# A change to a kernel

A Trainium2 kernel in Tile for eight cores. Each change is traced through the code before it is run; then its result is given, and at the end why.

## The inputs

From the reference program:

~~~python
kernel_name = 'mk_xattn_ffn_d1_seqx_r4_7411a9'
~~~

The reference program's inputs, by name, type and shape, before any split over the cores:

~~~text
x: bfloat16 [2, 512, 256]
ctx_1024: bfloat16 [2, 1024, 256]
L0_xattn_cos: bfloat16 [1024, 32]
L0_xattn_sin: bfloat16 [1024, 32]
L0_xattn_ln_lat_g: bfloat16 [256]
L0_xattn_ln_lat_b: bfloat16 [256]
L0_xattn_ln_ctx_g: bfloat16 [256]
L0_xattn_ln_ctx_b: bfloat16 [256]
L0_xattn_Wq: bfloat16 [256, 1024]
L0_xattn_Wkv: bfloat16 [256, 2048]
L0_xattn_Wo: bfloat16 [1024, 256]
L0_xattn_bo: bfloat16 [256]
L0_ffn_wg: bfloat16 [256, 8]
L0_ffn_W: bfloat16 [8, 256, 256]
L0_ffn_b: bfloat16 [8, 256]
~~~

## The kernel

This version passes the check below. Lines that stand in the diff are not repeated here, as marked.

~~~python
import numpy as np
import concourse.bass as bass
from concourse import mybir
from concourse.masks import make_identity
BF = mybir.dt.bfloat16
F32 = mybir.dt.float32
# ... lines 7 to 18 stand in the diff
E_HI = float(np.exp(np.float64(11.0 + SHIFT)))
E_LO = float(np.exp(np.float64(-11.0 + SHIFT)))
SCALE = 0.125
# ... lines 22 to 390 stand in the diff
                wo_mm(1)
                t.matmul(x1[:, 0:D], ones_row[:], bo_sb[:], start=False, stop=True)
                wu = big("wu2")
                warm(wu[:, 512:1024], 6)
                st2 = cp.tile([128, 6], F32, name="st2")
                mv2 = cp.tile([128, 2], F32, name="mv2")
                ln2 = cp.tile([128, 1], F32, name="ln2")
                rs2 = cp.tile([128, 1], F32, name="rs2")
                h_sb = cp.tile([128, D], BF, name="h_sb")
                x1s = cp.tile([128, D], F32, name="x1s")
                hT = cp.tile([128, 2, 128], BF, name="hT")
                v.bn_stats(st2[:], x1[:, 0:D])
                v.bn_aggr(mv2[:], st2[:])
                s.activation(ln2[:], mv2[:, 1:2], AF.Ln, bias=eps_c[:, 0:1])
                s.activation(rs2[:], ln2[:], AF.Exp, scale=-0.5)
                v.tensor_scalar(h_sb[:], x1[:, 0:D], mv2[:, 0:1], rs2[:], op0=OP.subtract, op1=OP.mult)
                s.copy(x1s[:], x1[:, 0:D])
                tp = one("htp", BF)
                for k in range(2):
                    t.transpose(tp[:, k * 128:(k + 1) * 128], h_sb[:, k * 128:(k + 1) * 128], ident[:])
                v.tensor_copy(hT[:].rearrange("p k n -> p (k n)"), tp[:, 0:256])
                lg = wu
                for k in range(2):
                    t.matmul(lg[:, 0:NE], hT[:, k], wg_sb[:, k], start=k == 0, stop=k == 1)
                ysb = cp.tile([128, NE * D], BF, name="ysb")
                for c in range(4):
                    for k in range(2):
                        t.matmul(ys[c // 2][:, (c % 2) * 512:(c % 2 + 1) * 512], hT[:, k], weT[:, k, c * 512:(c + 1) * 512], start=False, stop=k == 1)
                m8 = cp.tile([128, 8], F32, name="m8")
                i8 = cp.tile([128, 8], U32, name="i8")
                nm = cp.tile([128, 1], F32, name="nm")
                esum = cp.tile([128, 1], F32, name="esum")
                ej = cp.tile([128, NE], F32, name="ej")
                gate = cp.tile([128, 1], F32, name="gate")
                ohf = cp.tile([128, NE], F32, name="ohf")
                ohg = cp.tile([128, NE], F32, name="ohg")
                dg = cp.tile([128, NE, 128], BF, name="dg")
# ... lines 428 to 435 stand in the diff
                for e in range(NE):
                    v.tensor_scalar(dg[:, e], ident[:], ohf[:, e:e + 1], None, op0=OP.mult)
                for c in range(4):
                    sl = slice(c * 512, (c + 1) * 512)
                    if c == 2:
                        v.tensor_copy(ysb[:, sl], ys[c // 2][:, (c % 2) * 512:(c % 2 + 1) * 512])
                    else:
                        s.copy(ysb[:, sl], ys[c // 2][:, (c % 2) * 512:(c % 2 + 1) * 512])
                v.reciprocal(gate[:], esum[:])
                v.tensor_scalar(ohg[:], ohf[:], gate[:], None, op0=OP.mult)
                yo = one("yo")
                for e in range(NE):
                    t.matmul(yo[:, 0:D], dg[:, e], ysb[:, e * D:(e + 1) * D], start=e == 0, stop=e == NE - 1)
                loc = one("loc")
                t.matmul(loc[:, 0:NE], Lm[:], ohb[:], start=True, stop=False)
                for c in range(8):
                    t.matmul(loc[:, 0:NE], pm[:, c], oh_all[:, c], start=False, stop=c == 7)
                kj = cp.tile([128, NE], F32, name="kj")
# ... lines 454 to 463 stand in the diff
~~~

## The check

Each version is built for the chip and then run in the instruction-level simulator with its race detector on. The run must end, and the outputs must be finite and agree with the reference within bounds. A version can fail by a data race, a semaphore race, a deadlock, NaN or inf, wrong values, a read of memory that it has not written, or a refusal by the build. The simulator fills memory that was never written with NaN and refuses most reads of bytes that still belong to an earlier tile. Tile gives a tile its slot at its first write; tiles of one tag take their slots in the order in which the code first writes them, while other ready work may be reordered; a deadlock over slots is found when the kernel is built.

## Change 1, to the kernel above

~~~diff
--- before.py
+++ after.py
@@ -7,12 +7,8 @@
 U32 = mybir.dt.uint32
 AF = mybir.ActivationFunctionType
 OP = mybir.AluOpType
-AX = mybir.AxisListType
 ET = mybir.EngineType
 HD = 64
-HPC = 4
-N = 512
-S = 1024
 D = 256
 EPS = 1e-5
 SHIFT = -50.0
@@ -22,369 +18,331 @@
 NE = 8
 CAP = 128.0
 GROUPS = [list(range(8))]
+ALL = ("core_a", "core_b", "hbm")
 def input_shard_spec():
     return {
-        "ctx_1024": ("core_a", None, None),
-        "L0_xattn_Wq": (None, ("core_b", "hbm")),
+        "x": ("core_a", ("core_b", "hbm"), None),
+        "ctx_1024": ("core_a", ("core_b", "hbm"), None),
+        "L0_xattn_Wq": (None, ALL),
     }
 def kernel(tc, ins, outs):
     nc = tc.nc
     v, s, g, t, sy = nc.vector, nc.scalar, nc.gpsimd, nc.tensor, nc.sync
     out = outs[0]
-    x = ins["x"]
-    ctx = ins["ctx_1024"]
     Wkv = ins["L0_xattn_Wkv"]
     with tc.sbuf_pool(name="c", bufs=1) as cp, tc.sbuf_pool(name="w", bufs=2) as wp, \
             tc.psum_pool(name="ps", bufs=1) as pp:
         def big(name):
             return pp.tile([128, 1024], F32, name=name, tag="big", bufs=3)
+        def bigb(name):
+            return pp.tile([128, 2048], BF, name=name, tag="big", bufs=3)
         def one(name, dt=F32):
             return pp.tile([128, 512 if dt == F32 else 1024], dt, name=name, tag="one", bufs=2)
-        ctx_sb = cp.tile([128, 8, D], BF, name="ctx_sb")
-        x_sb = cp.tile([128, 4, D], BF, name="x_sb")
-        wk_sb = cp.tile([128, 2, 256], BF, name="wk_sb")
-        wv_sb = cp.tile([128, 2, 256], BF, name="wv_sb")
-        wq_sb = cp.tile([128, 2, 256], BF, name="wq_sb")
-        cs_sb = cp.tile([128, 2, 8, 32], BF, name="cs_sb")
+        x_sb = cp.tile([128, D], BF, name="x_sb")
+        ctx_sb = cp.tile([128, 2, D], BF, name="ctx_sb")
+        wk_sb = cp.tile([128, 2, 128], BF, name="wk_sb")
+        wv_sb = cp.tile([128, 2, 128], BF, name="wv_sb")
+        wq_sb = cp.tile([128, 2, 128], BF, name="wq_sb")
+        cs_sb = cp.tile([128, 2, 4, 2, 32], BF, name="cs_sb")
         gbr = cp.tile([8, 128], BF, name="gbr")
-        xo_sb = cp.tile([128, D], BF, name="xo_sb")
         wo_sb = cp.tile([128, 8, D], BF, name="wo_sb")
+        we_sb = [cp.tile([128, 4, 2, D], BF, name=f"we_sb{i}") for i in range(2)]
         weT = cp.tile([128, 2, NE * D], BF, name="weT")
         wg_sb = cp.tile([128, 2, NE], BF, name="wg_sb")
         bo_sb = cp.tile([1, D], BF, name="bo_sb")
         be_sb = cp.tile([1, NE * D], BF, name="be_sb")
         pid = sy.partition_id()
-        ctx_v = ctx[0, :, :].rearrange("(p t) d -> p t d", t=8)
-        s.dma_start(out=ctx_sb[:, 0:4], in_=ctx_v[:, 0:4])
+        s.dma_start(out=x_sb[:], in_=ins["x"][0, :, :])
+        s.dma_start(out=ctx_sb[:], in_=ins["ctx_1024"][0, :, :].rearrange("(p t) d -> p t d", t=2))
         s.preload_act_table_set("natural_log_exp_and_others")
-        s.dma_start(out=cs_sb[:, 0], in_=ins["L0_xattn_cos"][:, :].rearrange("(p t) c -> p t c", t=8))
-        s.dma_start(out=cs_sb[:, 1], in_=ins["L0_xattn_sin"][:, :].rearrange("(p t) c -> p t c", t=8))
-        s.dma_start(out=wq_sb[:], in_=ins["L0_xattn_Wq"][:, :].rearrange("(k p) c -> p k c", p=128))
-        s.dma_start(out=ctx_sb[:, 4:8], in_=ctx_v[:, 4:8])
-        xb = x[bass.ds(pid // 4, 1), :, :]
-        sy.dma_start(out=x_sb[:], in_=xb.rearrange("b (j p) d -> p (b j) d", p=128))
+        for a, nm in enumerate(("L0_xattn_cos", "L0_xattn_sin")):
+            s.dma_start(out=cs_sb[:, a], in_=ins[nm][:, :].rearrange("(g p t) c -> p g t c", g=4, t=2))
         wkv_v = Wkv[:, :].rearrange("(k p) c -> p k c", p=128)
-        off = (pid % 4) * 256
-        sy.dma_start(out=wk_sb[:], in_=wkv_v[:, :, bass.ds(off, 256)])
-        sy.dma_start(out=wv_sb[:], in_=wkv_v[:, :, bass.ds(off + 1024, 256)])
+        sy.dma_start(out=wk_sb[:], in_=wkv_v[:, :, bass.ds(pid * 128, 128)])
+        sy.dma_start(out=wq_sb[:], in_=ins["L0_xattn_Wq"][:, :].rearrange("(k p) c -> p k c", p=128))
+        sy.dma_start(out=wv_sb[:], in_=wkv_v[:, :, bass.ds(pid * 128 + 1024, 128)])
+        we_v = ins["L0_ffn_W"][:, :, :].rearrange("e (q p) h -> p e q h", p=128)
+        sy.dma_start(out=we_sb[0][:], in_=we_v[:, 0:4])
         for i, nm in enumerate(("L0_xattn_ln_lat_g", "L0_xattn_ln_lat_b", "L0_xattn_ln_ctx_g", "L0_xattn_ln_ctx_b")):
             g.dma_start(out=gbr[2 * i:2 * i + 2, :], in_=ins[nm][:].rearrange("(k p) -> k p", p=128))
-        for b in range(2):
-            sy.dma_start(out=xo_sb[b * 64:(b + 1) * 64, :], in_=x[b, bass.ds(pid * 64, 64), :])
-        sy.dma_start(out=wo_sb[:], in_=ins["L0_xattn_Wo"][:, :].rearrange("(k p) d -> p k d", p=128))
         sy.dma_start(out=wg_sb[:], in_=ins["L0_ffn_wg"][:, :].rearrange("(k p) e -> p k e", p=128))
         sy.dma_start(out=bo_sb[:], in_=ins["L0_xattn_bo"][:].rearrange("(o d) -> o d", o=1))
         sy.dma_start(out=be_sb[:], in_=ins["L0_ffn_b"][:, :].rearrange("(o e) d -> o (e d)", o=1))
-        we_v = ins["L0_ffn_W"][:, :, :].rearrange("e f h -> (e f) h")
-        for k in range(2):
-            sy.dma_start_transpose(out=weT[:, k], in_=we_v[:, k * 128:(k + 1) * 128])
+        def late_loads():
+            sy.dma_start(out=wo_sb[:], in_=ins["L0_xattn_Wo"][:, :].rearrange("(k p) d -> p k d", p=128))
+            sy.dma_start(out=we_sb[1][:], in_=we_v[:, 4:8])
         ident = cp.tile([128, 128], BF, name="ident")
-        make_identity(nc, ident[:])
         ones_row = cp.tile([1, 128], BF, name="ones_row")
-        v.memset(ones_row[:], 1.0)
         eps_c = cp.tile([128, 2], F32, name="eps_c")
-        v.memset(eps_c[:, 0:1], EPS)
-        v.memset(eps_c[:, 1:2], EPS * EPS)
-        va = cp.tile([128, 8, HPC, HD + 1], BF, name="va")
-        v.memset(va[:, :, :, HD:HD + 1], 1.0)
-        wsw = cp.tile([128, 2, HPC, HD], BF, name="wsw")
-        wk4 = wk_sb[:].rearrange("p k (h c) -> p k h c", h=HPC)
-        csx = cp.tile([128, 8, 2, 4, 32], BF, name="csx")
-        def cs_build(eng, a, half):
-            sl = slice(half * 4, half * 4 + 4)
-            src = cs_sb[:, a, sl].unsqueeze(2).to_broadcast([128, 4, 4, 32])
-            if eng is s:
-                s.copy(csx[:, sl, a], src)
-            else:
-                eng.tensor_copy(csx[:, sl, a], src)
-        cs_build(g, 0, 1)
-        cs_build(g, 1, 1)
-        g.tensor_copy(wsw[:, :, :, 32:64], wk4[:, :, :, 0:32])
-        g.tensor_scalar(wsw[:, :, :, 0:32], wk4[:, :, :, 32:64], -1.0, None, op0=OP.mult)
+        va = [cp.tile([128, 8, 2, HD + 1], BF, name=f"va{b}") for b in range(2)]
+        zw = cp.tile([128, 512], BF, name="zw")
+        wsw = cp.tile([128, 2, 2, HD], BF, name="wsw")
+        csx = cp.tile([128, 2, 2, 4, 4, 32], BF, name="csx")
+        cT = [cp.tile([128, 2, 512], BF, name=f"cT{i}") for i in range(2)]
         iota_e = cp.tile([128, NE], F32, name="iota_e")
         Lm = cp.tile([128, 128], BF, name="Lm")
         pmt = cp.tile([128, 16, 128], BF, name="pmt")
         pm = cp.tile([128, 8, 128], BF, name="pm")
-        g.iota(iota_e[:], pattern=[[1, NE]], base=0, channel_multiplier=0, allow_small_or_imprecise_dtypes=True)
-        g.memset(Lm[:], 0.0)
-        g.memset(Lm[0:64, 0:64], 1.0)
-        g.memset(Lm[64:128, 64:128], 1.0)
-        g.affine_select(out=Lm[:], in_=Lm[:], compare_op=OP.is_ge, fill=0.0, base=-1,
-                        pattern=[[1, 128]], channel_multiplier=-1)
-        g.memset(pmt[:], 0.0)
-        g.memset(pmt[0:64, :, 64:128], 1.0)
-        g.memset(pmt[0:64, 0:8, 0:64], 1.0)
-        g.memset(pmt[64:128, 0:8, 64:128], 1.0)
-        pid_g = g.partition_id()
-        g.tensor_copy(pm[:], pmt[:, bass.ds(8 - pid_g, 8), :])
-        st = cp.tile([128, 12, 6], F32, name="st")
-        mv = cp.tile([128, 12, 2], F32, name="mv")
-        lnv = cp.tile([128, 12], F32, name="lnv")
-        rs = cp.tile([128, 12], F32, name="rs")
-        ctxn = cp.tile([128, 8, D], BF, name="ctxn")
-        xn = cp.tile([128, 4, D], BF, name="xn")
-        ctxT = cp.tile([128, 2, S], BF, name="ctxT")
-        xT = cp.tile([128, 2, N], BF, name="xT")
-        cT = cp.tile([128, 2, S], BF, name="cT")
+        st = cp.tile([128, 3, 6], F32, name="st")
+        mv = cp.tile([128, 3, 2], F32, name="mv")
+        lnv = cp.tile([128, 3], F32, name="lnv")
+        rs = cp.tile([128, 3], F32, name="rs")
+        xn = cp.tile([128, 1, D], BF, name="xn")
+        ctxn = cp.tile([128, 2, D], BF, name="ctxn")
+        xTl = cp.tile([128, 2, 128], BF, name="xTl")
+        cTl = [cp.tile([128, 2, 128], BF, name=f"cTl{i}") for i in range(2)]
+        xall = cp.tile([128, 8, 2, 128], BF, name="xall")
+        call = [cp.tile([128, 8, 2, 128], BF, name=f"call{i}") for i in range(2)]
         gbf = cp.tile([128, 8], F32, name="gbf")
-        qT = cp.tile([128, 2, N], BF, name="qT")
-        kT = cp.tile([128, 2, S], BF, name="kT")
-        on = cp.tile([128, 4, HPC, HD], BF, name="on")
-        ot = [cp.tile([128, N], BF, name=f"ot{p}") for p in range(2)]
-        rcv = [cp.tile([128, 8, 64], BF, name=f"rcv{p}") for p in range(2)]
-        zw = cp.tile([128, 512], BF, name="zw")
-        v.memset(zw[:], 0.0)
+        qT = [cp.tile([128, 2, 256], BF, name=f"qT{n}") for n in range(2)]
+        kT = [[cp.tile([128, 512], BF, name=f"kT{b}{i}") for i in range(2)] for b in range(2)]
+        on = [[cp.tile([128, 2, 2, HD], BF, name=f"on{b}{n}") for n in range(2)] for b in range(2)]
+        ot = [cp.tile([128, 8, 64], BF, name=f"ot{n}") for n in range(2)]
+        rcv = [cp.tile([128, 8, 64], BF, name=f"rcv{n}") for n in range(2)]
+        oh_all = cp.tile([128, 8, NE], BF, name="oh_all")
+        ohb = cp.tile([128, NE], BF, name="ohb")
+        fin = cp.tile([128, D], BF, name="fin")
+        fin_all = [cp.tile([64, 8, D], BF, name=f"fin_all{b}") for b in range(2)]
         def warm(ps, n):
             for _ in range(n):
                 t.matmul(ps, zw[:, 0:128], zw[:], start=True, stop=True)
-        def stats(lo, hi):
-            for i in range(lo, hi + 1):
-                if i < hi:
-                    v.bn_stats(st[:, i], ctx_sb[:, i] if i < 8 else x_sb[:, i - 8])
-                if i > lo:
-                    v.bn_aggr(mv[:, i - 1], st[:, i - 1])
         def rstd(lo, hi, scale, col):
             s.activation(lnv[:, lo:hi], mv[:, lo:hi, 1], AF.Ln, scale=scale, bias=eps_c[:, col:col + 1])
             s.activation(rs[:, lo:hi], lnv[:, lo:hi], AF.Exp, scale=-0.5)
-        def norm(i):
-            src = ctx_sb[:, i] if i < 8 else x_sb[:, i - 8]
-            dst = ctxn[:, i] if i < 8 else xn[:, i - 8]
+        def norm(dst, src, i):
             v.tensor_scalar(dst, src, mv[:, i, 0:1], rs[:, i:i + 1], op0=OP.subtract, op1=OP.mult)
-        def transp(src, lo, hi, name):
-            tp = one(name, BF)
-            for i in range(lo, hi):
-                for k in range(2):
-                    c = k * 512 + (i - lo) * 128
-                    t.transpose(tp[:, c:c + 128], src[:, i, k * 128:(k + 1) * 128], ident[:])
-            return tp
-        def aff(eng, dst, src, gi, k):
+        def aff(dst, src, gi, k):
+            v.tensor_scalar(dst, src, gbf[:, gi + k:gi + k + 1], gbf[:, gi + 2 + k:gi + 3 + k], op0=OP.mult, op1=OP.add)
+        def cs_build(eng, a, i):
+            src = cs_sb[:, a, :, i].unsqueeze(2).to_broadcast([128, 4, 4, 32])
             if eng is s:
-                s.activation(dst, src, AF.Identity, scale=gbf[:, gi + k:gi + k + 1], bias=gbf[:, gi + 2 + k:gi + 3 + k])
+                s.copy(csx[:, i, a], src)
             else:
-                v.tensor_scalar(dst, src, gbf[:, gi + k:gi + k + 1], gbf[:, gi + 2 + k:gi + 3 + k], op0=OP.mult, op1=OP.add)
-        def cs_transp(half):
+                eng.tensor_copy(csx[:, i, a], src)
+        def cs_transp(i):
             cps = one("cps", BF)
             for a in range(2):
-                for i in range(4):
-                    c = a * 512 + i * 128
-                    t.transpose(cps[:, c:c + 128], csx[:, half * 4 + i, a].rearrange("p r c -> p (r c)"), ident[:])
+                for j in range(4):
+                    c = a * 512 + j * 128
+                    t.transpose(cps[:, c:c + 128], csx[:, i, a, j].rearrange("p r c -> p (r c)"), ident[:])
             return cps
-        def cs_evac(eng, half, cps):
-            dst, src = cT[:, :, half * 512:(half + 1) * 512], cps[:].rearrange("p (a n) -> p a n", a=2)
+        def transp(tp, c0, src):
+            for k in range(2):
+                t.transpose(tp[:, c0 + k * 128:c0 + (k + 1) * 128], src[:, k * 128:(k + 1) * 128], ident[:])
+        def we_transp(q, tp):
+            for k in range(2):
+                for e in range(2):
+                    for fq in range(2):
+                        c = k * 512 + e * 256 + fq * 128
+                        ee = 2 * q + e
+                        t.transpose(tp[:, c:c + 128], we_sb[ee // 4][:, ee % 4, fq, k * 128:(k + 1) * 128], ident[:])
+        def we_evac(eng, q, tp):
+            dst, src = weT[:, :, q * 512:(q + 1) * 512], tp[:, 0:1024].rearrange("p (k n) -> p k n", k=2)
             if eng is s:
                 s.copy(dst, src)
             else:
                 v.tensor_copy(dst, src)
-        def mm_k(p, c0, c1, kk):
-            n = c1 - c0
-            o = c0 % 512
+        def mm_k(b, i, kk):
             for w in range(2):
                 for k in range(2):
-                    lhs = wk_sb[:, k, p * 128:(p + 1) * 128] if w == 0 else wsw[:, k, 2 * p:2 * p + 2].rearrange("p h c -> p (h c)")
-                    t.matmul(kk[:, w * 512 + o:w * 512 + o + n], lhs, ctxT[:, k, c0:c1], start=k == 0, stop=k == 1)
-        def ev_k(p, c0, c1, kk, eng=None):
-            n = c1 - c0
-            o = c0 % 512
+                    lhs = wk_sb[:, k] if w == 0 else wsw[:, k].rearrange("p h c -> p (h c)")
+                    t.matmul(kk[:, w * 512:(w + 1) * 512], lhs, call[i][:, b * 4:(b + 1) * 4, k], start=k == 0, stop=k == 1)
+        def ev_k(b, i, kk, eng, parts=1):
+            n = 512 // parts
             t1 = wp.tile([128, 2, 512], BF, name="kt1", bufs=2)
-            for w in range(2):
-                v.tensor_tensor(t1[:, w, 0:n], kk[:, w * 512 + o:w * 512 + o + n], cT[:, w, c0:c1], op=OP.mult)
-            (eng or v).tensor_tensor(kT[:, p, c0:c1], t1[:, 0, 0:n], t1[:, 1, 0:n], op=OP.add)
-        def mm_q(p, n0, n1, ps):
-            for k in range(2):
-                t.matmul(ps, wq_sb[:, k, p * 128:(p + 1) * 128], xT[:, k, n0:n1], start=k == 0, stop=k == 1)
-        def mm_v(t0, ps):
-            for i in range(4):
-                for k in range(2):
-                    t.matmul(ps[:, i * 256:(i + 1) * 256], ctxT[:, k, (t0 + i) * 128:(t0 + i + 1) * 128], wv_sb[:, k], start=k == 0, stop=k == 1)
-        def ev_v(t0, ps):
-            v.tensor_copy(va[:, t0:t0 + 4, :, 0:HD], ps[:].rearrange("p (i h c) -> p i h c", i=4, h=HPC))
+            for q in range(parts):
+                sl = slice(q * n, (q + 1) * n)
+                for w in range(2):
+                    v.tensor_tensor(t1[:, w, sl], kk[:, w * 512 + q * n:w * 512 + (q + 1) * n], cT[i][:, w, sl], op=OP.mult)
+                eng.tensor_tensor(kT[b][i][:, sl], t1[:, 0, sl], t1[:, 1, sl], op=OP.add)
+        def mm_q(n, qq):
+            for b in range(2):
+                for k in range(2):
+                    t.matmul(qq[:, b * 256:(b + 1) * 256], wq_sb[:, k], xall[:, b * 4:(b + 1) * 4, k, n * 64:(n + 1) * 64], start=k == 0, stop=k == 1)
+        def ev_q(eng, n, qq):
+            dst = qT[n][:].rearrange("p b n -> p (b n)")
+            if eng is s:
+                s.copy(dst, qq[:, 0:512])
+            else:
+                v.tensor_copy(dst, qq[:, 0:512])
+        def mm_v(b, i, vv):
+            for gg in range(4):
+                for k in range(2):
+                    t.matmul(vv[:, gg * 128:(gg + 1) * 128], call[i][:, b * 4 + gg, k], wv_sb[:, k], start=k == 0, stop=k == 1)
+        def ev_v(eng, b, i, vv):
+            dst = va[b][:, i * 4:(i + 1) * 4, :, 0:HD]
+            src = vv[:, 0:512].rearrange("p (g h c) -> p g h c", g=4, h=2)
+            if eng is s:
+                s.copy(dst, src)
+            else:
+                v.tensor_copy(dst, src)
         P = {}
         O = {}
-        def qk(p, sp, nh):
+        cnt = {}
+        def qk(b, n, i, gp):
             ps = big("sps")
-            for i in range(2):
-                tt = sp * 2 + i
+            for u in range(2):
+                gg = gp * 2 + u
                 for h in range(2):
-                    c = h * 512 + i * 256
-                    t.matmul(ps[:, c:c + 256], kT[h * 64:(h + 1) * 64, p, tt * 128:(tt + 1) * 128],
-                             qT[h * 64:(h + 1) * 64, p, nh * 256:(nh + 1) * 256], start=True, stop=True)
-            p_sb = wp.tile([128, 2, 2, 256], BF, name="p_sb", bufs=10)
+                    c = h * 512 + u * 256
+                    t.matmul(ps[:, c:c + 256], kT[b][i][h * 64:(h + 1) * 64, gg * 128:(gg + 1) * 128],
+                             qT[n][h * 64:(h + 1) * 64, b], start=True, stop=True)
+            p_sb = wp.tile([128, 2, 2, 256], BF, name="p_sb", bufs=8)
             s.activation(p_sb[:].rearrange("p h i n -> p (h i n)"), ps[:], AF.Exp, scale=SCALE, bias=SHIFT)
-            P[p, sp, nh] = p_sb
-        def cl(p, sp, nh):
-            v.tensor_scalar(P[p, sp, nh][:], P[p, sp, nh][:], E_HI, E_LO, op0=OP.min, op1=OP.max)
-        cnt = {}
-        def av(p, sp, nh):
+            P[b, n, i, gp] = p_sb
+        def cl(key):
+            v.tensor_scalar(P[key][:], P[key][:], E_HI, E_LO, op0=OP.min, op1=OP.max)
+        def av(b, n, i, gp):
+            if (b, n) not in O:
+                O[b, n] = pp.tile([128, 4, HD + 1], F32, name="ops", tag="one", bufs=2)
+                cnt[b, n] = 0
             for h in range(2):
-                hh = 2 * p + h
-                if hh not in O:
-                    O[hh] = pp.tile([128, 4, HD + 1], F32, name="ops", tag="one", bufs=2)
+                for u in range(2):
+                    for jj in range(2):
+                        cnt[b, n] += 1
+                        t.matmul(O[b, n][:, jj * 2 + h], P[b, n, i, gp][:, h, u, jj * 128:(jj + 1) * 128], va[b][:, i * 4 + gp * 2 + u, h],
+                                 start=cnt[b, n] == 1, stop=cnt[b, n] == 32, skip_group_check=True)
+        def fin_o(b, n):
+            rz = wp.tile([128, 4, 1], F32, name="rz", bufs=2)
+            v.reciprocal(rz[:], O[b, n][:, :, HD:HD + 1])
+            v.tensor_tensor(on[b][n][:].rearrange("p j h d -> p (j h) d"), O[b, n][:, :, 0:HD], rz[:].to_broadcast([128, 4, HD]), op=OP.mult)
+        def otr(b, n, tp):
+            for jj in range(2):
+                t.transpose(tp[:, b * 1024 + jj * 128:b * 1024 + (jj + 1) * 128], on[b][n][:, jj].rearrange("p h d -> p (h d)"), ident[:])
+            v.tensor_copy(ot[n][:, b * 4:(b + 1) * 4].rearrange("p s f -> p (s f)"), tp[:, b * 1024:b * 1024 + 256])
+        with tc.manual_schedule(engines={ET.PE, ET.Activation, ET.DVE, ET.Pool}):
+            make_identity(nc, ident[:])
+            v.memset(zw[:], 0.0)
+            v.memset(ones_row[:], 1.0)
+            v.memset(eps_c[:, 0:1], EPS)
+            v.memset(eps_c[:, 1:2], EPS * EPS)
+            for b in range(2):
+                v.memset(va[b][:, :, :, HD:HD + 1], 1.0)
+            shared = [xall[:], call[0][:], call[1][:], rcv[0][:], rcv[1][:], oh_all[:], fin_all[0][:], fin_all[1][:]]
+            with tc.collective(replica_groups=GROUPS, shared_outs=shared, sems=8) as cc:
+                def bcast(i, dst, src):
+                    cc.remote_dma_broadcast_einops(dst[:], src, remote_sem=cc.sems[i], repeat="R p k n -> S p R k n")
+                    cc.wait_inc(cc.sems[i], 16, acquire=[dst[:]])
+                def a2a(n):
+                    cc.remote_dma_broadcast_einops(rcv[n][:], ot[n][:], remote_sem=cc.sems[3 + n], rearrange="R p S f -> S p R f")
+                    cc.wait_inc(cc.sems[3 + n], 16, acquire=[rcv[n][:]])
+                wu = big("wu")
+                warm(wu[:, 0:512], 8)
+                gps = one("gps", BF)
+                t.transpose(gps[:, 0:8], gbr[:], ident[0:8, 0:8])
+                cs_build(g, 0, 1)
+                cs_build(g, 1, 1)
+                v.bn_stats(st[:, 0], x_sb[:])
+                v.bn_stats(st[:, 1], ctx_sb[:, 0])
+                v.bn_aggr(mv[:, 0], st[:, 0])
+                rstd(0, 1, 1.0 + EPS, 1)
+                cs_build(s, 0, 0)
+                v.bn_stats(st[:, 2], ctx_sb[:, 1])
+                v.bn_aggr(mv[:, 1], st[:, 1])
+                v.bn_aggr(mv[:, 2], st[:, 2])
+                rstd(1, 3, 1.0, 0)
+                cs_build(s, 1, 0)
+                norm(xn[:, 0], x_sb[:], 0)
+                tpx = one("tpx", BF)
+                transp(tpx, 0, xn[:, 0])
+                v.tensor_copy(gbf[:], gps[:, 0:8])
+                norm(ctxn[:, 0], ctx_sb[:, 0], 1)
+                for k in range(2):
+                    aff(xTl[:, k], tpx[:, k * 128:(k + 1) * 128], 0, k)
+                bcast(0, xall, xTl[:])
+                norm(ctxn[:, 1], ctx_sb[:, 1], 2)
                 for i in range(2):
-                    for j in range(2):
-                        cnt[hh] = cnt.get(hh, 0) + 1
-                        t.matmul(O[hh][:, nh * 2 + j], P[p, sp, nh][:, h, i, j * 128:(j + 1) * 128], va[:, sp * 2 + i, hh],
-                                 start=cnt[hh] == 1, stop=cnt[hh] == 32, skip_group_check=True)
-        def fin_o(hh, j0, j1):
-            nj = j1 - j0
-            rz = wp.tile([128, 4, 1], F32, name="rz", bufs=4)
-            v.reciprocal(rz[:, 0:nj], O[hh][:, j0:j1, HD:HD + 1])
-            v.tensor_tensor(on[:, j0:j1, hh], O[hh][:, j0:j1, 0:HD], rz[:, 0:nj].to_broadcast([128, nj, HD]), op=OP.mult)
-        def otr(p, j0, j1, tp):
-            for j in range(j0, j1):
-                t.transpose(tp[:, j * 128:(j + 1) * 128], on[:, j, 2 * p:2 * p + 2].rearrange("p h d -> p (h d)"), ident[:])
-            v.tensor_copy(ot[p][:, j0 * 128:j1 * 128], tp[:, j0 * 128:j1 * 128])
-        def bigb(name):
-            return pp.tile([128, 2048], BF, name=name, tag="big", bufs=3)
-        def send(p, cc):
-            cc.remote_dma_broadcast_einops(rcv[p][:], ot[p][:].rearrange("p (s f) -> p s f", s=8), remote_sem=cc.sems[p],
-                                           rearrange="R p S f -> S p R f")
-            cc.wait_inc(cc.sems[p], 16, acquire=[rcv[p][:]])
-        oh_all = cp.tile([128, 8, NE], BF, name="oh_all")
-        ohb = cp.tile([128, NE], BF, name="ohb")
-        fin = cp.tile([128, D], BF, name="fin")
-        fin_all = [cp.tile([64, 8, D], BF, name=f"fin_all{b}") for b in range(2)]
-        ENG = {ET.PE, ET.Activation, ET.DVE, ET.Pool}
-        with tc.manual_schedule(engines={ET.PE, ET.Activation, ET.DVE}):
-            wu = big("wu")
-            warm(wu[:, 0:512], 10)
-            cs_build(s, 0, 0)
-            cs_build(s, 1, 0)
-            gps = one("gps", BF)
-            t.transpose(gps[:, 0:8], gbr[:], ident[0:8, 0:8])
-            cps0 = cs_transp(0)
-            stats(0, 4)
-            rstd(0, 4, 1.0, 0)
-            stats(8, 10)
-            rstd(8, 10, 1.0 + EPS, 1)
-            cs_evac(s, 0, cps0)
-            for i in range(4):
-                norm(i)
-            v.tensor_copy(gbf[:], gps[:, 0:8])
-            tpc = transp(ctxn, 0, 4, "tpc0")
-            norm(8)
-            norm(9)
-            tpx = transp(xn, 0, 2, "tpx0")
-            aff(s, ctxT[:, 0, 0:512], tpc[:, 0:512], 4, 0)
-            aff(v, ctxT[:, 1, 0:512], tpc[:, 512:1024], 4, 1)
-            aff(s, xT[:, 0, 0:256], tpx[:, 0:256], 0, 0)
-            aff(v, xT[:, 1, 0:256], tpx[:, 512:768], 0, 1)
-            kk = big("kk0")
-            qq = big("qq0")
-            mm_k(0, 0, 256, kk)
-            mm_q(0, 0, 256, qq[:, 0:256])
-            mm_k(0, 256, 512, kk)
-            ev_k(0, 0, 256, kk)
-            s.copy(qT[:, 0, 0:256], qq[:, 0:256])
-            qk(0, 0, 0)
-            stats(10, 12)
-            rstd(10, 12, 1.0 + EPS, 1)
-            ev_k(0, 256, 512, kk)
-            qk(0, 1, 0)
-            norm(10)
-            norm(11)
-            tpx = transp(xn, 2, 4, "tpx1")
-            aff(v, xT[:, 0, 256:512], tpx[:, 0:256], 0, 0)
-            aff(v, xT[:, 1, 256:512], tpx[:, 512:768], 0, 1)
-            mm_q(0, 256, 512, qq[:, 512:768])
-            cl(0, 0, 0)
-            v.tensor_copy(qT[:, 0, 256:512], qq[:, 512:768])
-            qk(0, 0, 1)
-            stats(4, 8)
-            rstd(4, 8, 1.0, 0)
-            cl(0, 1, 0)
-            qk(0, 1, 1)
-            for i in range(4, 8):
-                norm(i)
-            cps1 = cs_transp(1)
-            tpc = transp(ctxn, 4, 8, "tpc1")
-            cs_evac(v, 1, cps1)
-            for k in range(2):
-                aff(v, ctxT[:, k, 512:1024], tpc[:, k * 512:(k + 1) * 512], 4, k)
-            cl(0, 0, 1)
-            kk = big("kk1")
-            mm_k(0, 512, 768, kk)
-            mm_k(0, 768, 1024, kk)
-            ev_k(0, 512, 1024, kk)
-            qk(0, 2, 0)
-            cl(0, 1, 1)
-            vv = big("vv0")
-            mm_v(0, vv)
-            qk(0, 3, 0)
-            ev_v(0, vv)
-            av(0, 0, 0)
-            av(0, 1, 0)
-            cl(0, 2, 0)
-            vv = big("vv1")
-            mm_v(4, vv)
-            qk(0, 2, 1)
-            av(0, 0, 1)
-            av(0, 1, 1)
-            ev_v(4, vv)
-            cl(0, 3, 0)
-            kk = big("kk2")
-            mm_k(1, 0, 512, kk)
-            qk(0, 3, 1)
-            av(0, 2, 0)
-            ev_k(1, 0, 512, kk, g)
-            qq = big("qq1")
-            mm_q(1, 0, 512, qq[:, 0:512])
-            av(0, 3, 0)
-            v.tensor_copy(qT[:, 1], qq[:, 0:512])
-            cl(0, 2, 1)
-            qk(1, 0, 0)
-            fin_o(0, 0, 2)
-            fin_o(1, 0, 2)
-            av(0, 2, 1)
-            kk = big("kk3")
-            mm_k(1, 512, 1024, kk)
-            cl(0, 3, 1)
-            qk(1, 1, 0)
-            av(0, 3, 1)
-            ev_k(1, 512, 1024, kk, g)
-        with tc.collective(replica_groups=GROUPS, shared_outs=[rcv[0][:], rcv[1][:], oh_all[:], fin_all[0][:], fin_all[1][:]], sems=5) as cc:
-            with tc.manual_schedule(engines={ET.PE, ET.Activation, ET.DVE}):
-                fin_o(0, 2, 4)
-                fin_o(1, 2, 4)
-                qk(1, 2, 0)
-                cl(1, 0, 0)
-                tp = bigb("otp0")
-                otr(0, 0, 4, tp)
-                send(0, cc)
-                qk(1, 3, 0)
-                av(1, 0, 0)
-                cl(1, 1, 0)
-                qk(1, 0, 1)
-                av(1, 1, 0)
-                cl(1, 2, 0)
-                qk(1, 1, 1)
-                av(1, 2, 0)
-                cl(1, 3, 0)
-                qk(1, 2, 1)
-                av(1, 3, 0)
-                cl(1, 0, 1)
-                fin_o(2, 0, 2)
-                qk(1, 3, 1)
-                av(1, 0, 1)
-                fin_o(3, 0, 2)
-                cl(1, 1, 1)
-                av(1, 1, 1)
-                tp = bigb("otp1")
-                otr(1, 0, 2, tp)
-                cl(1, 2, 1)
-                av(1, 2, 1)
-                cl(1, 3, 1)
-                av(1, 3, 1)
-                fin_o(2, 2, 4)
-                fin_o(3, 2, 4)
-                otr(1, 2, 4, tp)
-                send(1, cc)
+                    tpc = one("tpc", BF)
+                    transp(tpc, 0, ctxn[:, i])
+                    for k in range(2):
+                        aff(cTl[i][:, k], tpc[:, k * 128:(k + 1) * 128], 4, k)
+                g.tensor_copy(wsw[:, :, :, 32:64], wk_sb[:].rearrange("p k (h c) -> p k h c", h=2)[:, :, :, 0:32])
+                g.tensor_scalar(wsw[:, :, :, 0:32], wk_sb[:].rearrange("p k (h c) -> p k h c", h=2)[:, :, :, 32:64], -1.0, None, op0=OP.mult)
+                for i in range(2):
+                    bcast(1 + i, call[i], cTl[i][:])
+                for i in range(2):
+                    cps = cs_transp(i)
+                    s.copy(cT[i][:], cps[:].rearrange("p (a n) -> p a n", a=2))
+                for q in range(2):
+                    tp = bigb("wtp")
+                    we_transp(q, tp)
+                    we_evac(v, q, tp)
+                g.iota(iota_e[:], pattern=[[1, NE]], base=0, channel_multiplier=0, allow_small_or_imprecise_dtypes=True)
+                g.memset(Lm[:], 1.0)
+                g.affine_select(out=Lm[:], in_=Lm[:], compare_op=OP.is_ge, fill=0.0, base=-1,
+                                pattern=[[1, 128]], channel_multiplier=-1)
+                g.memset(pmt[:, 0:8], 1.0)
+                g.memset(pmt[:, 8:16], 0.0)
+                wu = big("wu1")
+                warm(wu[:, 0:512], 8)
+                qq = big("qq0")
+                mm_q(0, qq)
+                ev_q(s, 0, qq)
+                kk = big("kk00")
+                mm_k(0, 0, kk)
+                ev_k(0, 0, kk, v, parts=2)
+                v.memset(wo_sb[0:1, 0, 0:1], 0.0)
+                v.memset(we_sb[1][0:1, 0, 0, 0:1], 0.0)
+                late_loads()
+                order = [(0, 0, 0, 0), (0, 0, 0, 1), (1, 0, 0, 0), (1, 0, 0, 1), (0, 0, 1, 0), (0, 0, 1, 1), (1, 0, 1, 0), (1, 0, 1, 1)]
+                order += [(b, 1, i, gp) for b in range(2) for i in range(2) for gp in range(2)]
+                L = len(order)
+                def f_k(b, i, eng, parts=1):
+                    kk = big("kk")
+                    mm_k(b, i, kk)
+                    ev_k(b, i, kk, eng, parts)
+                def f_v(b, i, eng):
+                    vv = big("vv")
+                    mm_v(b, i, vv)
+                    ev_v(eng, b, i, vv)
+                def f_q():
+                    qq = big("qq1")
+                    mm_q(1, qq)
+                    ev_q(v, 1, qq)
+                def f_send0():
+                    a2a(0)
+                def f_otr(b, n):
+                    if (n,) not in O:
+                        O[(n,)] = bigb("otp")
+                    otr(b, n, O[(n,)])
+                fills = {0: [lambda: f_k(1, 0, v)], 1: [lambda: f_v(0, 0, v)], 2: [lambda: f_k(0, 1, v)],
+                         3: [lambda: f_v(1, 0, v)], 4: [lambda: f_k(1, 1, g)],
+                         5: [lambda: f_v(0, 1, v)], 6: [lambda: f_v(1, 1, v)], 7: [f_q],
+                         9: [lambda: fin_o(0, 0), lambda: fin_o(1, 0)],
+                         10: [lambda: f_otr(0, 0), lambda: f_otr(1, 0), f_send0]}
+                avq = []
+                qk(*order[0])
+                qk(*order[1])
+                avd = 2
+                for m in range(L):
+                    for f in fills.get(m, []):
+                        f()
+                    if m + 2 < L:
+                        qk(*order[m + 2])
+                    cl(order[m])
+                    if m == 9:
+                        g.tensor_copy(pm[:], pmt[:, bass.ds(8 - g.partition_id(), 8), :])
+                    lag = avd if m < 12 else 1
+                    avq.append(order[m])
+                    while len(avq) >= lag and (len(avq) > 1 or m == L - 1 or lag == 1):
+                        av(*avq.pop(0))
+                while avq:
+                    av(*avq.pop(0))
+                tp1 = bigb("otp1")
+                for b in range(2):
+                    fin_o(b, 1)
+                    otr(b, 1, tp1)
+                a2a(1)
                 x1 = one("x1")
-                t.matmul(x1[:, 0:D], ident[:], xo_sb[:], start=True, stop=False)
-                def wo_mm(p):
-                    for gg in range(4):
-                        for b in range(2):
-                            t.matmul(x1[b * 64:(b + 1) * 64, 0:D], rcv[p][:, b * 4 + gg], wo_sb[:, 2 * gg + p], start=False, stop=False, skip_group_check=True)
+                t.matmul(x1[:, 0:D], ident[:], x_sb[:], start=True, stop=False)
+                def wo_mm(n):
+                    for r in range(8):
+                        t.matmul(x1[n * 64:(n + 1) * 64, 0:D], rcv[n][:, r], wo_sb[:, r], start=False, stop=False, skip_group_check=True)
                 wo_mm(0)
+                for q in range(2, 4):
+                    tp = bigb("wtp")
+                    we_transp(q, tp)
+                    we_evac(s if q == 2 else v, q, tp)
                 ys = [big("y0"), big("y1")]
                 for c in range(4):
                     t.matmul(ys[c // 2][:, (c % 2) * 512:(c % 2 + 1) * 512], ones_row[:], be_sb[:, c * 512:(c + 1) * 512], start=True, stop=False)
@@ -428,8 +386,8 @@
                 v.max(m8[:], lg[:, 0:NE])
                 v.max_index(i8[:], m8[:], lg[:, 0:NE])
                 v.tensor_scalar(ohb[:], iota_e[:], i8[:, 0:1], None, op0=OP.is_equal)
-                cc.remote_dma_broadcast_einops(oh_all[:], ohb[:], remote_sem=cc.sems[2], repeat="R p e -> S p R e")
-                cc.wait_inc(cc.sems[2], 16, acquire=[oh_all[:]])
+                cc.remote_dma_broadcast_einops(oh_all[:], ohb[:], remote_sem=cc.sems[5], repeat="R p e -> S p R e")
+                cc.wait_inc(cc.sems[5], 16, acquire=[oh_all[:]])
                 v.tensor_scalar(ohf[:], iota_e[:], i8[:, 0:1], None, op0=OP.is_equal)
                 v.tensor_scalar(nm[:], m8[:, 0:1], -1.0, None, op0=OP.mult)
                 s.activation(ej[:], lg[:, 0:NE], AF.Exp, bias=nm[:], accum_out=esum[:])
@@ -454,10 +412,11 @@
                 kg = cp.tile([128, 1], F32, name="kg")
                 v.scalar_tensor_tensor(kj[:], loc[:, 0:NE], CAP, ohg[:], op0=OP.is_lt, op1=OP.mult, accum_out=kg[:])
                 v.scalar_tensor_tensor(fin[:], yo[:, 0:D], kg[:], x1s[:], op0=OP.mult, op1=OP.add)
-            for b in range(2):
-                cc.remote_dma_broadcast_einops(fin_all[b][:], fin[b * 64:(b + 1) * 64, :], remote_sem=cc.sems[3 + b], repeat="R p f -> S p R f")
-            for b in range(2):
-                cc.wait_inc(cc.sems[3 + b], 16, acquire=[fin_all[b][:]])
+                for b in range(2):
+                    cc.remote_dma_broadcast_einops(fin_all[b][:], fin[b * 64:(b + 1) * 64, :], remote_sem=cc.sems[6 + b], repeat="R p f -> S p R f")
+                for b in range(2):
+                    cc.wait_inc(cc.sems[6 + b], 16, acquire=[fin_all[b][:]])
+        out_v = out[:, :, :].rearrange("b (j u i) f -> u i (b j) f", u=2, i=64)
         for b in range(2):
             eng = sy if b == 0 else s
-            eng.dma_start(out=out[b, :, :].rearrange("(c i) f -> i c f", i=64), in_=fin_all[b][:])
+            eng.dma_start(out=out_v[b], in_=fin_all[b][:])
~~~

### Trace

Step 1. Hunks in order.
- Constants: `AX`, `HPC`, `N`, `S` go.
- Sharding: `x` and `ctx_1024` are sharded per core, and `Wq` eight ways. `x_sb` becomes [128, 256], `ctx_sb` [128, 2, 256], and `wk_sb`/`wv_sb`/`wq_sb` [128, 2, 128].
- `we_sb[0]`, `we_sb[1]` plus `we_transp`/`we_evac` replace the DMA transposes into `weT`.
- New gathered tiles `xall`, `call[0]`, `call[1]`. `qT[n]`, `kT[b][i]`, `va[b]`, `on`, `ot[n]`, `rcv[n]` are split into separate tiles.
- One manual schedule inside one collective, with `sems=8`: 0 to 2 broadcasts, 3 and 4 all-to-all, 5 one-hot, 6 and 7 output.
- The attention loop is driven by `order`, `fills` and `avq`, using tag "big" (3 slots of 2 banks) and tag "one" (2 slots of 1 bank).
- Tail: semaphore numbers change, the final broadcasts move into the schedule, and the output view changes.

Step 2. Names and deleted constants. Does a surviving line use `HPC`, `N`, `S` or `AX`? The new tile shapes use literals. `bo_sb`, `be_sb`, `wg_sb`, `ident`, `ones_row`, `iota_e`, `Lm`, `pm` are all still created. The residual is now `x_sb` in `t.matmul(x1[:, 0:D], ident[:], x_sb[:], start=True, stop=False)`, loaded by the first DMA. No printed line is left with a dangling name.

Step 3. PSUM capacity. "big" is 1024 fp32 or 2048 bf16, 4 KiB, so 2 banks, times 3 is 6. "one" is 512 fp32 or 1024 bf16, 2 KiB, times 2 is 2. The sum is 8 banks, exactly what PSUM has per partition in the Trainium skill's PSUM page.

Step 4. Tag "one" before the loop. Order of first writes: `gps`, `tpx`, `tpc`, `tpc`, `cps`, `cps`. The first `tpc` needs the slot of `gps`, whose last reader is `v.tensor_copy(gbf[:], gps[:, 0:8])`, written before it. The second needs the slot of `tpx`, read by `aff(xTl[:, k], ...)` earlier. Each `cps` needs a `tpc` that both `aff` calls have read. This order has no cycle.

Step 5. Semaphores. `bcast(0, ...)`, then `bcast(1 + i, ...)` for i = 0, 1, use 0, 1, 2. `a2a(0)` and `a2a(1)` use 3 and 4. The one-hot uses 5, and the final pair `cc.sems[6 + b]` uses 6 and 7. Every index is used once with a wait of 16, within `sems=8`, so no two transfers share a count.

Step 6. `va` and the accumulators. `lag` is 2 for m < 12, so `av(order[m-1])` runs at trip m. At m = 1, `av(0,0,0,0)` needs `va[0]` groups 0 to 3, and `f_v(0, 0, v)` is a fill of trip 1, run first. At m = 3, `av(1,0,0,0)` needs `va[1]` groups 0 to 3, and fill 3 is `f_v(1, 0, v)`. At m = 5, `av(0,0,1,0)` needs `va[0]` groups 4 to 7, from fill 5. At m = 7, `av(1,0,1,0)` needs `va[1]` groups 4 to 7, from fill 6. All four are written first.
Each `av` adds 8 to `cnt`; four calls per (b, n) give 32, agreeing with `stop=cnt[b, n] == 32`. `O[0,0]` and `O[1,0]` get their last call by m = 8, and `fin_o` for both is at m = 9, before `O[0,1]` is written by that trip's `av(order[8])`. The two "one" slots suffice. At m = 12 `lag` turns 1 and two entries pop; m = 15 empties the list.

Step 7. `kT` in the loop. Before it, `ev_k(0, 0, kk, v, parts=2)` writes `kT[0][0]`, which `qk(order[0])` and `qk(order[1])` use. Trip m runs its fills, then `qk(*order[m + 2])`. At m = 0, fill `f_k(1, 0)` precedes `qk(1,0,0,0)`. At m = 2, `f_k(0, 1)` precedes `qk(0,0,1,0)`. At m = 4, `f_k(1, 1, g)` precedes `qk(1,0,1,0)`. Every `kT` tile is written exactly at the trip that first reads it, with no trip to spare.

Step 8. `qT` by the same count. Who writes `qT[1]` before its first read? `qk` reads `qT[n][h * 64:(h + 1) * 64, b]`. The printed list holds eight tuples with n = 0, at indices 0 to 7. `order += [(b, 1, i, gp) ...]` starts with `order[8] = (0, 1, 0, 0)`.
Trip m = 6 runs its only fill, `f_v(1, 1, v)`, then finds m + 2 = 8 < 16 and issues `qk(0, 1, 0, 0)`, whose moving operand is `qT[1][0:64, 0]` and `qT[1][64:128, 0]`.
The only calls of `ev_q` are `ev_q(s, 0, qq)` before the loop, writing `qT[0]`, and `ev_q(v, 1, qq)` inside `f_q`. `f_q` is `7: [f_q]`, so it is traced in trip 7, after that `qk`.
The pattern in step 7 put each producer in trip j - 2 for first use at index j; here it would have been 6, and it stands at 7.

Step 9. Can a dependency rescue it? Dependencies follow the traced order: the read in trip 6 comes first, so the write in trip 7 would be ordered after the read, not before it. `qT[1]` is a `cp` tile with its own name and bufs=1, with no memset, DMA or copy before. It has no slot by a first write at the time of the read. The four matmuls of `qk(0,1,0,0)` therefore read bytes never written, on every schedule. If run, the bytes would be NaN and reach `ps` and `p_sb`; the unwritten read itself is met earlier. Whether the builder or the simulator reports it is not shown by these lines.

Step 10. Remaining places, briefly.
- `f_otr(0, 0)` and `f_otr(1, 0)` share one "big" tile. The offsets `b * 1024` put b = 1 in its second bank, within 2048 elements.
- `wo_mm(n)` pairs `rcv[n][:, r]` with `wo_sb[:, r]`: core r owns the 128 channels of its two heads, so the row blocks match.
- `late_loads()` follows the two one-element memsets of `wo_sb` and `we_sb[1]`; its DMAs write the same bytes later, and `we_transp(2, ...)` and `wo_mm(0)` read after that.
- `out_v` merges b (stride 512 rows) and j (4 steps of 128 rows), which is uniform, and u picks the 64-row half that `fin[b * 64:(b + 1) * 64]` carries.

Step 11. Weighing. Slots, semaphores, `kT` and `va` hold in the lines traced. The certain fault is the read of `qT[1]` in trip 6, one trip before `f_q` creates its data. It needs no particular timing. The forecast is a failure as a read of memory not yet written. A lesser chance is that it first surfaces as a build-time refusal or slot deadlock, since the tile has no slot when read.

Verdict before the run: it reads memory that it has not written, or goes out of bounds (chance of passing: 3 in 100).

### Result

The version read memory that it had not written, or went out of bounds.

~~~text
concourse.bass_interp.WorkerFailure: Worker process crashed during simulation: 1 (exit code 1), 2 (exit code 1), 3 (exit code 1), 4 (exit code 1), 5 (exit code 1), 6 (exit code 1), 7 (exit code 1), 8 (exit code 1)
Worker 1 raised RuntimeError: Attempt to read data for sbuf tensor qT1_163 (id: 48) accessed memory that's uninitialized
(The other workers' errors are in this exception's `raised`, and on stderr.)
~~~

## Trying a fix

Steps 8 and 9 found this fault. The `qT1_163` of the message is `qT[1]`, read by `qk(0, 1, 0, 0)` in trip 6, while `7: [f_q]` writes it only in trip 7. A repair has to place that writer before the read, at the latest among the fills of trip 6.

~~~diff
--- before.py
+++ after.py
@@ -308,5 +308,5 @@
                 fills = {0: [lambda: f_k(1, 0, v)], 1: [lambda: f_v(0, 0, v)], 2: [lambda: f_k(0, 1, v)],
                          3: [lambda: f_v(1, 0, v)], 4: [lambda: f_k(1, 1, g)],
-                         5: [lambda: f_v(0, 1, v)], 6: [lambda: f_v(1, 1, v)], 7: [f_q],
+                         5: [lambda: f_v(0, 1, v)], 6: [lambda: f_v(1, 1, v), f_q],
                          9: [lambda: fin_o(0, 0), lambda: fin_o(1, 0)],
                          10: [lambda: f_otr(0, 0), lambda: f_otr(1, 0), f_send0]}
~~~

`ev_q(v, 1, qq)` now precedes the first `qk` on `qT[1]`, so the read waits for it. Trip 6 takes one more "big" slot and trip 7 one fewer; every earlier tile of that tag has its readers written before the slot is reused, so no deadlock is expected. The rest of the loop, both all-to-all exchanges and the tail may still hide a fault behind the crash, but the recount of `va`, `O`, row order and semaphores finds none. Chance of passing: 85 in 100.

The patched version passed the check.

The pass confirms that listing `f_q` among the fills of trip 6 cures the fault; the patched version was not run on a chip. No order beyond the needed one is added and no part of the change is given up. The code shows other places: `f_q` could stand in an earlier trip or before the loop, since `xall` and `wq_sb` are already written. The pass does not prove each hunk alone.

## Why change 1 failed

The rule is in the code: a fill that writes what `qk(*order[j])` reads must stand at trip j - 2 or earlier, because each trip runs its fills and then `qk(*order[m + 2])`. That an unwritten read is refused is the check's own rule. Before the change straight-line code gave this order: `v.tensor_copy(qT[:, 1], qq[:, 0:512])` stood before `qk(1, 0, 0)`.

A chip would be harmed too (not run): the matmuls would take whatever bytes lay in SBUF, and the scores of batch 0, half 1, first group pair would be wrong.

The trace in hindsight. The forecast was right. Steps 8 and 9 decided it, and the patched version moves exactly the entry that step 8 names.

Step 7 overstates with "Every `kT` tile is written exactly at the trip that first reads it": three of the four are. `kT[0][0]` is written and first read before the loop, as the same step says earlier.

Step 1 has the nesting the wrong way round: `with tc.collective(...)` stands inside `with tc.manual_schedule(...)`. It also counts `ot` and `rcv` among the tiles that the change splits; both were already lists of two tiles, `ot{p}` and `rcv{p}`, and only their index changes its meaning, for `ot` also the shape. Step 6 says that each first `av` needs four groups of `va`, but `va[b][:, i * 4 + gp * 2 + u, h]` reads two per call, for example groups 0 and 1 at m = 1; the fill writes all four, so its conclusion stands.

Step 9 left open whether builder or simulator would report it, and step 11 kept a slot deadlock or build refusal as a lesser chance. The result settles both: the program was built, and the simulator refused the read of a placed tensor. The recounted numbers in steps 3 to 6 hold: 8 banks, 8 matmuls per `av`, 32 per accumulator, eight semaphores used once.

To carry over. When a software-pipelined loop issues work two trips ahead and its producers sit in a table keyed by trip and run before that work within a trip, check for each tile which that early work reads that its producer's trip is at most the index of its first consumer minus two. After moving an entry, check the slots and first readers of the trips it left and joined.
